# A change to a kernel

A Trainium2 kernel in raw Bass. Each change is traced through the code before it is run; then its result is given, and at the end why.

## The inputs

From the reference program:

~~~python
kernel_name = 'mk_adaln_d2_jaxref_r8_19e8a1'
~~~

The reference program's inputs, by name, type and shape:

~~~text
L0_attn_x: float32 [1, 2048, 128]
L0_attn_ln_w: float32 [4, 128]
L0_attn_ln_b: float32 [4, 128]
L0_attn_log_dt: float32 [4, 128]
L0_attn_A_re_log: float32 [4, 128, 32]
L0_attn_A_im: float32 [4, 128, 32]
L0_attn_C_re: float32 [4, 128, 32]
L0_attn_C_im: float32 [4, 128, 32]
L0_attn_D_skip: float32 [4, 128]
L0_attn_W_out: float32 [4, 256, 128]
L0_attn_b_out: float32 [4, 256]
L0_ffn_P_w: float32 [64, 128]
L0_ffn_U1: float32 [12, 64]
L0_ffn_U2: float32 [12, 64]
L0_ffn_U3: float32 [12, 64]
L0_ffn_W1: float32 [12, 512, 128]
L0_ffn_W2: float32 [12, 128, 512]
L0_ffn_b2: float32 [12, 128]
L0_c: float32 [1, 128]
L0_wmod: float32 [128, 768]
L1_attn_Wq: float32 [128, 128]
L1_attn_Wf: float32 [128, 128]
L1_attn_Wi: float32 [128, 128]
L1_attn_Wo: float32 [128, 128]
L1_ffn_wqkv: float32 [2, 128, 1536]
L1_ffn_q_scale: float32 [2, 64]
L1_ffn_k_scale: float32 [2, 64]
L1_ffn_wo: float32 [2, 512, 128]
L1_ffn_ln_g: float32 [2, 128]
L1_ffn_ln_b: float32 [2, 128]
L1_ffn_w1: float32 [2, 128, 682]
L1_ffn_b1: float32 [2, 682]
L1_ffn_w2: float32 [2, 341, 128]
L1_ffn_b2: float32 [2, 128]
L1_c: float32 [1, 128]
L1_wmod: float32 [128, 768]
~~~

## The kernel

This version passes the check below. Parts that the changes do not touch are left out, as marked.

~~~python
import math
from contextlib import ExitStack
import numpy as np
import concourse.bass as bass
from concourse import mybir
STAGE = "full"
F32 = mybir.dt.float32
ALU = mybir.AluOpType
ACT = mybir.ActivationFunctionType
AX = mybir.AxisListType
P = 128
N_TOK = 2048
TILES = N_TOK // P
BLOCKS = N_TOK // 512
EPS_LN = 1e-5
S4_LAYERS = 4
MODES = 32
GROUPS = P // MODES
HG = P // GROUPS
CHUNK = 64
CHUNKS = N_TOK // CHUNK
LOW = 16
HIGH = CHUNK // LOW
NEAR = LOW + HIGH
ONE = LOW - 2
N_EXP = NEAR + CHUNKS
MAGIC = 1.5 * 2.0 ** 23
# ... lines 28 to 31 left out
PIECE = HG // PIECES
EXPERTS, TOP, HIDDEN, ADDR = 12, 3, 512, 64
# ... lines 34 to 36 left out
DEPTH, HEADS, HEAD_DIM, WINDOW = 2, 8, 64, 64
# ... lines 38 to 42 left out
def rotary_tables():
# ... lines 44 to 49 left out
    scale = base[None, :] ** power[:, None]
# ... lines 51 to 61 left out
class Chain:
# ... lines 63 to 65 left out
    def mark(self, instruction):
        instruction.then_inc(self.semaphore, 1)
# ... lines 68 to 71 left out
    def link(self, instruction):
        self.mark(instruction)
        self.wait()
    def body(self, step, per_step):
        self.start, self.per_step = self.n, per_step
        self.base, self.seen = step * per_step + self.start, 0
        self.n = self.base
# ... lines 79 to 82 left out
def program(nc, dram, out, stage):
    ctx = ExitStack()
    with ctx:
        sems = {}
        def sem(name):
            if name not in sems:
                sems[name] = ctx.enter_context(nc.semaphore(name))
            return sems[name]
        ARENA = 53000
        arena = ctx.enter_context(nc.sbuf_tensor("arena", [P, ARENA], F32))
        bank = [ctx.enter_context(nc.psum_tensor(f"bank{i}", [P, 512], F32)) for i in range(8)]
# ... lines 94 to 103 left out
        def keep(*dims, parts=P):
            at = top[0]
            top[0] += int(np.prod(dims))
            return carve(at, *dims, parts=parts)
        xT = keep(N_TOK)
        hT = keep(N_TOK)
# ... lines 110 to 127 left out
        zu = keep(P, CHUNKS)
# ... lines 129 to 149 left out
        expo = keep(N_EXP)
        exps = keep(2, HG)
        dta = keep(2, HG)
        theta = keep(HG, N_EXP)
        turns = keep(HG, N_EXP)
        sn = keep(HG, N_EXP)
        cosn = keep(HG, N_EXP)
        anc_re = keep(HG, NEAR)
        anc_im = keep(HG, NEAR)
        mag = keep(HG, NEAR)
        tanh = keep(HG)
        r_chunk = keep(HG)
        small = [keep(HG) for _ in range(12)]
# ... lines 163 to 168 stand in the diff
        w2_sb = keep(EXPERTS, HID_CHUNKS, P)
        share1 = keep(EXPERTS, 512)
        share2 = keep(EXPERTS, 512)
# ... lines 172 to 208 left out
        wo_sb = keep(4, P)
# ... lines 210 to 238 left out
        oT = keep(4, 512)
# ... lines 240 to 243 left out
        k_pad = nc.dram_tensor("k_pad", [P, 2 * CHUNK], F32, kind="Internal").ap()
# ... lines 245 to 249 left out
        def ln_pe_tokens(pe, src, written=None, base=0):
# ... lines 251 to 285 left out
        def ln_pool(pool, n):
            pool.wait_ge(sem("ln_aggr"), n * TILES + TILES)
            nc.gpsimd.tensor_tensor(var_eps, mean_var[:, :, 1], eps_col, ALU.add).then_inc(sem("ln_eps"), 1)
            pool.wait_ge(sem("ln_eps"), n + 1)
            nc.gpsimd.tensor_tensor(rstd, var_eps, neg_half, ALU.pow).then_inc(sem("ln_rstd"), 1)
        def ln_act(act, n, out_name, dst, scale, bias):
            for b in range(BLOCKS):
                act.wait_ge(sem("ln_back"), going_back(n) * BLOCKS + b + 1)
                nc.scalar.activation(dst[:, 512 * b:512 * b + 512], bank[4 + b][:, :], ACT.Identity,
                                     bias=bias, scale=scale).then_inc(sem(out_name), 1)
        def s4_dve_angles(dve, G):
            V = nc.vector
            dve.wait_ge(sem("s4_exps"), G + 1)
            V.scalar_tensor_tensor(dta[:, 0, :], exps[:, 1, :], -1.0, exps[:, 0, :], ALU.mult, ALU.mult)
            V.tensor_tensor(dta[:, 1, :], prm[:, 2, :], exps[:, 0, :], ALU.mult).then_inc(sem("s4_dta"), 1)
            dve.wait_ge(sem("s4_dta"), G + 1)
            V.tensor_tensor(mag, dta[:, 0, :].unsqueeze(2).to_broadcast([P, HG, NEAR]),
                            expo[:, 0:NEAR].unsqueeze(1).to_broadcast([P, HG, NEAR]), ALU.mult).then_inc(sem("s4_marg"), 1)
# ... lines 304 to 314 stand in the diff
        def s4_dve_powers(dve, chain, G):
            V = nc.vector
# ... lines 317 to 328 stand in the diff
            link(V.scalar_tensor_tensor(s1, mag[:, :, ONE], 1.0, tanh, ALU.add, ALU.mult))
            link(V.tensor_tensor(s1, s1, cosn[:, :, ONE], ALU.mult))
            link(V.scalar_tensor_tensor(s1, s0, -2.0, s1, ALU.mult, ALU.add))
            e_re, e_im = s1, anc_im[:, :, ONE]
            V.tensor_tensor(s2, e_are, e_are, ALU.mult)
            link(V.tensor_tensor(s3, a_im, a_im, ALU.mult))
            link(V.tensor_tensor(s2, s2, s3, ALU.add))
# ... lines 336 to 348 left out
            V.tensor_tensor(cd_re, s4_, s6, ALU.subtract).then_inc(sem("s4_cd"), 1)
            link(V.tensor_tensor(cd_im, s7, s0, ALU.add))
            dve.wait_ge(sem("s4_cd"), G + 1)
# ... lines 352 to 356 left out
            V.tensor_tensor(c2_re, s3, s4_, ALU.subtract)
            V.tensor_tensor(c2_im, s5, s6, ALU.add).then_inc(sem("s4_coef"), 1)
            dve.wait_ge(sem("s4_coef"), G + 1)
            V.tensor_tensor(four(pow_re), hi(anc_re), lo(anc_re), ALU.mult)
            link(V.tensor_tensor(four(k_re), hi(anc_im), lo(anc_im), ALU.mult))
# ... lines 362 to 377 stand in the diff
            if more:
                s4_dve_angles(dve, L + 1)
            ln_dve_stats(dve, LN_S4 + L)
# ... lines 381 to 383 left out
            for c in range(TILES):
                last = V.scalar_tensor_tensor(z_tok[:, c, :], bank[c // 4][:, (c % 4) * P:(c % 4 + 1) * P], mean_var[:, c, 0:1],
                                              ln_wb[:, 0, :], ALU.subtract, ALU.mult)
# ... lines 387 to 389 left out
            for c in range(TILES):
                for half in range(2):
                    r = slice(CHUNK * half, CHUNK * half + CHUNK)
                    last = V.scalar_tensor_tensor(zu[0:CHUNK, :, 2 * c + half], z_tok[r, c, :], rstd[r, c:c + 1],
                                                  ln_wb[r, 1, :], ALU.mult, ALU.add)
            last.then_inc(sem("s4_z"), 1)
            if more:
                s4_dve_reduce(dve, chain, L + 1)
            for k in range(PIECES):
# ... lines 399 to 404 stand in the diff
            V.tensor_tensor(s_a, in_im, phi_s, ALU.mult)
            V.tensor_tensor(b_im, in_im, phi_c, ALU.mult)
            link(V.tensor_tensor(s_b, in_re, phi_s, ALU.mult))
            V.tensor_tensor(b_re, b_re, s_a, ALU.add)
            link(V.tensor_tensor(b_im, b_im, s_b, ALU.subtract))
            flat = lambda t: t.rearrange("p h c -> p (h c)")
            V.tensor_tensor_scan(flat(s_a), flat(decay), flat(b_re), 0.0, ALU.mult, ALU.add)
            link(V.tensor_tensor_scan(flat(s_b), flat(decay), flat(b_im), 0.0, ALU.mult, ALU.add))
# ... lines 413 to 421 left out
            V.scalar_tensor_tensor(u_im[:, :, 1:CHUNKS], sa_, -1.0, sb_, ALU.mult, ALU.subtract).then_inc(sem("s4_u"), 1)
# ... lines 423 to 427 left out
            for b in range(BLOCKS):
                dve.wait_ge(sem("s4_sig"), L * BLOCKS + b + 1)
                sl = slice(512 * b, 512 * b + 512)
                link(V.scalar_tensor_tensor(glu_sig[:, sl], bank[4 + 2 * (b % 2)][:, :], b_out[:, 0:1],
                                            glu_sig[:, sl], ALU.add, ALU.mult))
                V.tensor_tensor(hT[:, sl], hT[:, sl], glu_sig[:, sl], ALU.add).then_inc(sem("s4_h"), 1)
        def s4_pe_layer(pe, L, first):
# ... lines 435 to 438 left out
            pe.sem_inc(sem("pe_turn"), 1)
            for q in range(HG // 2):
                if q >= 4:
                    pe.wait_ge(sem("s4_back"), L * (HG // 2) + q - 3)
                    pe.sem_inc(sem("pe_turn"), 1)
# ... lines 444 to 448 left out
            for k in range(PIECES):
                pe.wait_ge(sem("s4_back"), L * (HG // 2) + HG // 2 - 3 + k)
                T.matmul(bank[4 + k][0:GROUPS, :], sel[:, 0, :], k_re[:, PIECE * k:PIECE * (k + 1), :], start=True, stop=False)
                T.matmul(bank[4 + k][0:GROUPS, :], sel[:, 1, :], k_im[:, PIECE * k:PIECE * (k + 1), :], start=False, stop=True).then_inc(sem("s4_k_ps"), 1)
# ... lines 453 to 455 left out
            T.matmul(bank[4][0:GROUPS, 0:HG], ident[0:GROUPS, 0:GROUPS], skip, start=False, stop=True).then_inc(sem("s4_k_ps"), 1)
            pe.wait_ge(sem("s4_z"), L + 1)
            pe.sem_inc(sem("pe_turn"), 1)
            for k in range(PIECES):
                for hh in range(PIECE * k, PIECE * (k + 1)):
                    for g in range(GROUPS):
                        last = T.matmul(bank[k][32 * g:32 * g + 32, 2 * MODES * (hh % PIECE):2 * MODES * (hh % PIECE + 1)],
                                        zu[0:CHUNK, HG * g + hh, :], back[:, hh, :, 32 * g:32 * g + 32], start=True, stop=True)
# ... lines 464 to 470 stand in the diff
                    for g in range(GROUPS):
                        last = T.matmul(bank[4 + k][32 * g:32 * g + 32, CHUNK * (hh % PIECE):CHUNK * (hh % PIECE + 1)],
                                        zu[:, HG * g + hh, :], tp[:, HG * g + hh, :], start=True, stop=True)
                last.then_inc(sem("s4_y_ps"), 1)
            pe.wait_ge(sem("s4_y_ps"), (L + 1) * PIECES)
            pe.sem_inc(sem("s4_tp_free"), 1)
            pe.wait_ge(sem("s4_yT"), L + 1)
            for b in range(BLOCKS):
                if b >= 2:
                    pe.wait_ge(sem("s4_h"), L * BLOCKS + b - 1)
                rhs = yT.rearrange("p (i c) -> p c i", c=CHUNKS)[:, 8 * b:8 * b + 8, :]
# ... lines 482 to 484 left out
        def s4_act_magnitudes(act, G):
            A = nc.scalar
            act.wait_ge(sem("s4_prm_in"), G * 16 + 16)
            A.activation(exps, prm[:, 0:2, :], ACT.Exp).then_inc(sem("s4_exps"), 1)
            act.wait_ge(sem("s4_dta"), G + 1)
            A.activation(tanh, dta[:, 0, :], ACT.Tanh, scale=0.5)
            A.activation(r_chunk, dta[:, 0, :], ACT.Exp, scale=float(CHUNK)).then_inc(sem("s4_mag"), 1)
            act.wait_ge(sem("s4_marg"), G + 1)
            A.activation(mag, mag, ACT.Exp).then_inc(sem("s4_mag"), 1)
        def s4_act_sines(act, G):
            A = nc.scalar
# ... lines 496 to 501 stand in the diff
                s4_act_magnitudes(act, L + 1)
            for q in range(HG // 2):
                act.wait_ge(sem("s4_back_ps"), L * (HG // 2) + q + 1)
                A.activation(back[:, 2 * q:2 * q + 2], bank[4 + q % 4][0:CHUNK, :].rearrange("p (a b c) -> p a b c", a=2, b=2), ACT.Copy).then_inc(sem("s4_back"), 1)
            for k in range(PIECES):
                act.wait_ge(sem("s4_k_ps"), L * (PIECES + 1) + k + 1)
                src = bank[4 + k][0:GROUPS, :].rearrange("p (a b) -> p a b", a=PIECE)
                A.activation(k_rows[:, PIECE * k:PIECE * (k + 1), 0:CHUNK - 1], src[:, :, 1:CHUNK], ACT.Copy).then_inc(sem("s4_k_rows"), 1)
# ... lines 510 to 515 stand in the diff
                act.wait_ge(sem("s4_y_ps"), L * PIECES + k + 1)
                A.activation(y_act.rearrange("p i h -> p h i")[:, PIECE * k:PIECE * (k + 1), :],
                             bank[4 + k][:, :].rearrange("p (h i) -> p h i", i=CHUNK)[:, :, ::-1],
                             ACT.Gelu_apprx_tanh).then_inc(sem("s4_y"), 1)
            act.wait_ge(sem("s4_yT"), L + 1)
            for b in range(BLOCKS):
                act.wait_ge(sem("s4_glu_ps"), L * BLOCKS + b + 1)
                A.activation(glu_sig[:, 512 * b:512 * b + 512], bank[5 + 2 * (b % 2)][:, :],
                             ACT.Sigmoid, bias=b_out[:, 1:2]).then_inc(sem("s4_sig"), 1)
        def s4_pool_powers(pool, chain, G):
            G_ = nc.gpsimd
            pool.wait_ge(sem("s4_anchors"), G + 1)
            G_.tensor_tensor(four(pow_im), hi(anc_re), lo(anc_im), ALU.mult)
            chain.link(G_.tensor_tensor(four(k_im), hi(anc_im), lo(anc_re), ALU.mult))
            G_.tensor_tensor(pow_im, pow_im, k_im, ALU.add).then_inc(sem("s4_pow_im"), 1)
# ... lines 531 to 536 stand in the diff
        g_x, g_y = (y.rearrange("p a b -> p (a b)")[:, 0:HG * CHUNKS].rearrange("p (h c) -> p h c", c=CHUNKS) for y in (theta, turns))
        def s4_layer_loads(sp, L):
            for dst, name in ((skip, "skip"), (ln_wb, "ln_wb"), (w_out, "w_out"), (b_out, "b_out")):
                sp.dma_start(dst, dram[name][L]).then_inc(sem("s4_layer_in"), 16)
        def s4_sp_layer(sp, L, more):
# ... lines 542 to 544 left out
            def turn():
                sp.sem_inc(sem("sp_turn"), 1)
# ... lines 547 to 549 left out
            for ri, src in ((0, pow_re), (1, pow_im)):
                for g in range(GROUPS):
                    at = CHUNK + MODES * ri
                    sp.dma_start(tp[at:at + MODES, HG * g:HG * (g + 1), :], src[32 * g:32 * g + 32]).then_inc(sem("s4_pow_moved"), 16)
# ... lines 554 to 560 left out
            sp.dma_start(k_pad[:, 0:CHUNK].rearrange("(g h) m -> g h m", g=GROUPS), k_rows).then_inc(sem("s4_k_out"), 16)
            sp.wait_ge(sem("s4_k_out"), k_out)
            turn()
            for g in range(GROUPS):
                src = bass.AP(tensor=k_pad.tensor, offset=g * HG * 2 * CHUNK, ap=[[1, CHUNK], [2 * CHUNK, HG], [1, CHUNK]])
# ... lines 566 to 575 stand in the diff
                s4_layer_loads(sp, L + 1)
        def moe_act(act):
            A = nc.scalar
            ln_act(act, LN_B, "lnB_out", hT, one_plus[:, 4:5], mod[:, 3:4])
            act.wait_ge(sem("moe_shifted"), 1)
            A.activation(weight, logit, ACT.Exp).then_inc(sem("moe_exp"), 1)
            with act.Fori(0, BLOCKS) as b:
                for m in range(HID_CHUNKS):
                    act.wait_ge(sem("moe_h"), b * HID_CHUNKS + m + 1)
                    A.activation(hid[:, m, :], bank[m][:, :], ACT.Gelu).then_inc(sem("moe_hid"), 1)
        def moe_dve(dve, link):
# ... lines 587 to 592 left out
            wide = [P, groups, EXPERTS]
# ... lines 594 to 609 left out
            V.tensor_tensor(g3(logit), g3(logit), top8[:, :, 0:1].to_broadcast(wide), ALU.subtract).then_inc(sem("moe_shifted"), 1)
# ... lines 611 to 619 left out
            V.tensor_tensor(g3(weight), g3(weight), total.unsqueeze(2).to_broadcast(wide), ALU.mult).then_inc(sem("moe_weight"), 1)
# ... lines 621 to 624 left out
        def moe_dve_blocks(dve, chain):
            V = nc.vector
            for name in ("moe_share_free1", "moe_share_free2", "moe_x_free", "moe_x"):
                dve.sem_inc(sem(name), 1)
            with dve.Fori(0, BLOCKS) as b:
# ... lines 630 to 632 left out
                for e in range(EXPERTS):
                    V.tensor_tensor(x_exp[:, e, :], hT[:, bass.ts(b, 512)], share1[:, e, :], ALU.mult).then_inc(sem("moe_xe"), 1)
                dve.wait_ge(sem("moe_xe"), b * EXPERTS + EXPERTS)
                dve.sem_inc(sem("moe_share_free1"), 1)
                dve.wait_ge(sem("moe_share_in2"), b * 16 + 16)
                for e in range(EXPERTS):
# ... lines 639 to 641 left out
                    if e:
                        dve.wait_ge(sem("moe_y_read"), b * EXPERTS + e + 1)
                        if e > 1:
                            chain.wait()
                        chain.mark(V.tensor_tensor(y_acc, y_acc, part, ALU.add))
                dve.sem_inc(sem("moe_share_free2"), 1)
                chain.wait()
                dve.wait_ge(sem("moe_b2_ps"), b + 1)
                chain.link(V.tensor_tensor(y_acc, y_acc, bank[6][:, :], ALU.add))
                V.scalar_tensor_tensor(xT[:, bass.ts(b, 512)], y_acc, gate[:, 5:6], xT[:, bass.ts(b, 512)],
                                       ALU.mult, ALU.add).then_inc(sem("moe_x"), 1)
                dve.wait_ge(sem("moe_x"), b + 2)
            chain.leave(BLOCKS)
        def moe_pe(pe):
# ... lines 656 to 660 left out
            for b in range(BLOCKS):
                pe.wait_ge(sem("lnB_out"), b + 1)
                T.matmul(bank[b][0:ADDR, :], pw_sb, hT[:, 512 * b:512 * b + 512], start=True, stop=True).then_inc(sem("moe_addr_ps"), 1)
# ... lines 664 to 678 left out
            with pe.Fori(0, BLOCKS) as b:
# ... lines 680 to 687 left out
                pe.sem_inc(sem("moe_x_free"), 1)
# ... lines 689 to 698 left out
        def gla_act(act):
            A = nc.scalar
            ln_act(act, LN_C, "lnC_out", hT, one_plus[:, 7:8], mod[:, 6:7])
            for k in range(8):
                act.wait_ge(sem("gla_max"), k + 1)
                for i in range(4):
                    c, j = 2 * k + i // 2, i % 2
                    last = A.activation(soft[:, c, j, :], bank[k][:, i * P:(i + 1) * P], ACT.Exp,
                                        bias=neg_max[:, c, j:j + 1], accum_out=soft_sum[:, c, j:j + 1])
                last.then_inc(sem("gla_exp"), 1)
            for b in range(BLOCKS):
                act.wait_ge(sem("gla_T_ps"), 2 * b + 2)
                sl = slice(512 * b, 512 * b + 512)
                A.activation(keepT[:, sl], bank[2 * b % 8 + 1][:, :], ACT.Copy)
                A.activation(kT[:, sl], bank[2 * b % 8 + 1][:, :], ACT.Copy, scale=-1.0, bias=1.0).then_inc(sem("gla_k"), 1)
        def gla_dve(dve, link):
# ... lines 715 to 733 left out
            for v in range(LIN_DIM):
                i = v % 2
                for b in range(BLOCKS):
                    dve.wait_ge(sem("gla_v_ps"), BLOCKS * v + b + 1)
                    sl = slice(512 * b, 512 * b + 512)
                    V.tensor_tensor(kv[i][:, sl], bank[b][:, :], kT[:, sl], ALU.mult).then_inc(sem("gla_kv"), 1)
# ... lines 740 to 742 left out
                V.tensor_tensor_scan(state[i], keepT, kv[i], 0.0, ALU.mult, ALU.add).then_inc(sem("gla_state"), 1)
            for b in range(BLOCKS):
                dve.wait_ge(sem("gla_o_ps"), b + 1)
                sl = slice(512 * b, 512 * b + 512)
                V.scalar_tensor_tensor(xT[:, sl], bank[4 + b][:, :], gate[:, 8:9], xT[:, sl], ALU.mult, ALU.add).then_inc(sem("gla_x"), 1)
        def gla_pe(pe):
# ... lines 749 to 765 left out
            def values(v):
                for b in range(BLOCKS):
                    if v:
                        pe.wait_ge(sem("gla_kv"), BLOCKS * (v - 1) + b + 1)
                    T.matmul(bank[b][:, :], wi_sb[:, v, :], hT[:, 512 * b:512 * b + 512], start=True, stop=True).then_inc(sem("gla_v_ps"), 1)
# ... lines 771 to 784 left out
        PROJECTED = ((0, 1, 2), (3, 6, 7))
        def ff_act(act):
            A = nc.scalar
            ln_act(act, LN_D, "lnD_out", hT, one_plus[:, 10:11], mod[:, 9:10])
            with act.Fori(0, DEPTH) as L:
                for c in range(TILES + 1):
                    if c:
                        act.wait_ge(sem("ff_norm2"), L * TILES + c)
                        A.activation(norms[:, c - 1], norms[:, c - 1], ACT.Sqrt).then_inc(sem("ff_norm"), 1)
                    if c < TILES:
# ... lines 795 to 798 left out
                        A.activation(squares[:, 2 * (c % 2)], bank[q][:, :], ACT.Square).then_inc(sem("ff_sq"), 1)
                        A.activation(squares[:, 2 * (c % 2) + 1], bank[k][:, :], ACT.Square).then_inc(sem("ff_sq"), 1)
# ... lines 801 to 803 left out
                        A.activation(v_tok[:, c, :], bank[v][:, :], ACT.Copy).then_inc(sem("ff_v"), 1)
                    if c:
                        for name, dst, bk in (("q", qhT, 4), ("k", khT, 5)):
                            act.wait_ge(sem(f"ff_{name}T_ps"), L * TILES + c)
                            A.activation(dst[:, :, (c - 1) * P:c * P], bank[bk][:, :].rearrange("p (j t) -> p j t", j=4),
                                         ACT.Copy).then_inc(sem(f"ff_{name}T"), 1)
                def exponentials(c):
                    act.wait_ge(sem("at_bias"), L * TILES + c + 1)
                    first = WINDOW if c == 0 else 0
                    for h in range(HEADS):
                        i = HEADS * (c % 2) + h
                        A.activation(scores[:, i, first:KEYS], scores[:, i, first:KEYS], ACT.Exp,
                                     scale=row_scale[:, c % 2, h:h + 1], bias=row_bias[:, c % 2, h:h + 1],
                                     accum_out=row_sum[:, c % 2, h:h + 1]).then_inc(sem("at_exp"), 1)
                exponentials(0)
                for c in range(TILES):
# ... lines 820 to 822 left out
                    A.activation(probsT[:, 4:8, :], bank[4][:, :].rearrange("p (a b) -> p a b", a=4), ACT.Copy).then_inc(sem("at_PT_act"), 1)
                    act.wait_ge(sem("at_o_ps"), L * TILES + c + 1)
                    if c % 4 == 0 and c:
                        act.wait_ge(sem("at_wo_ps"), L * BLOCKS + c // 4)
                    A.activation(oT[0:HEAD_DIM, :, (c % 4) * P:(c % 4 + 1) * P], bank[6][0:HEAD_DIM, :].rearrange("p (j t) -> p j t", j=4),
                                 ACT.Copy).then_inc(sem("at_o_even"), 1)
                for b in range(BLOCKS):
                    act.wait_ge(sem("ln_back"), (LN_FF - S4_LAYERS) * BLOCKS + L * BLOCKS + b + 1)
                    A.activation(nT[:, 512 * b:512 * b + 512], bank[4 + b][:, :], ACT.Identity, bias=cols[:, 8:9],
                                 scale=cols[:, 7:8]).then_inc(sem("ff_nT"), 1)
                n = len(FF_CHUNKS)
                for b in range(BLOCKS):
                    for i, (at, size) in enumerate(FF_CHUNKS):
# ... lines 836 to 839 left out
                        A.activation(ff_g[0:size, k % 2, :], bank[2 * (k % 2) + 1][0:size, :], ACT.Gelu,
                                     bias=cols[0:size, 3 + i:4 + i]).then_inc(sem("ff_gelu"), 1)
        def ff_dve(dve, chain):
# ... lines 843 to 847 left out
            dve.sem_inc(sem("ff_wqkv_free"), 1)
            dve.sem_inc(sem("ff_w_free"), 1)
            dve.sem_inc(sem("ff_tables_free"), 1)
            def shift(name):
                V.memset(sT[HEAD_DIM:P, 0:1], 0.0)
                V.tensor_copy(sT[0:HEAD_DIM, :], hT[0:HEAD_DIM, :])
                V.tensor_copy(sT[HEAD_DIM:P, 1:N_TOK], hT[HEAD_DIM:P, 0:N_TOK - 1]).then_inc(sem(name), 1)
            with dve.Fori(0, DEPTH) as L:
# ... lines 856 to 858 left out
                for c in range(TILES + 1):
                    i = c % 2
                    for j, dst in ((0, q_rot), (1, k_rot)):
                        if c < TILES:
# ... lines 863 to 865 left out
                            src = bank[PROJECTED[i][j]]
# ... lines 867 to 882 left out
                dve.sem_inc(sem("ff_wqkv_free"), 1)
                def maxima(c):
# ... lines 885 to 888 left out
                    for k in range(4):
# ... lines 890 to 892 left out
                        V.tensor_tensor(scores[:, h0:h0 + 3:2, first:KEYS], s2[:, :, first:KEYS],
                                        mask_sb[:, first:KEYS].unsqueeze(1).to_broadcast([P, 2, KEYS - first]),
                                        ALU.add).then_inc(sem("at_s"), 1)
# ... lines 896 to 898 left out
                    V.scalar_tensor_tensor(row_bias[:, i], row_max[:, i], -1.0, row_scale[:, i], ALU.mult, ALU.mult).then_inc(sem("at_bias"), 1)
                def inverse_sums(c):
                    dve.wait_ge(sem("at_exp"), L * HEADS * TILES + HEADS * (c + 1))
# ... lines 902 to 907 stand in the diff
                for c in range(TILES):
# ... lines 909 to 928 stand in the diff
                shift("ff_s2")
                ln_dve(dve, LN_FF + L, ff_norm)
                n = len(FF_CHUNKS)
                for b in range(BLOCKS):
                    for i, (at, size) in enumerate(FF_CHUNKS):
# ... lines 934 to 937 left out
                        V.scalar_tensor_tensor(ff_h[0:size, i, :], bank[2 * (k % 2)][0:size, :], cols[0:size, i:i + 1],
                                               ff_g[0:size, k % 2, :], ALU.add, ALU.mult).then_inc(sem("ff_act"), 1)
                    dve.wait_ge(sem("ff_y_ps"), L * BLOCKS + b + 1)
                    sl = slice(512 * b, 512 * b + 512)
                    V.scalar_tensor_tensor(hT[:, sl], bank[4 + b % 2][:, :], cols[:, 6:7], hT[:, sl], ALU.add, ALU.add).then_inc(sem("ff_x"), 1)
                dve.wait_ge(sem("ff_x"), L * BLOCKS + BLOCKS)
                dve.sem_inc(sem("ff_w_free"), 1)
            chain.leave(DEPTH)
            for b in range(BLOCKS):
                sl = slice(512 * b, 512 * b + 512)
                V.scalar_tensor_tensor(xT[:, sl], hT[:, sl], gate[:, 11:12], xT[:, sl], ALU.mult, ALU.add).then_inc(sem("x_ff"), 1)
        def ff_pe(pe):
# ... lines 950 to 954 left out
            with pe.Fori(0, DEPTH) as L:
# ... lines 956 to 980 left out
                def score(c):
                    first = WINDOW if c == 0 else 0
                    for k in range(4):
                        for i in range(2):
# ... lines 985 to 987 left out
                            r = slice(64 * i, 64 * i + 64)
                            last = T.matmul(bank[bk][:, KEYS * slot + first:KEYS * (slot + 1)], qhT[r, k, c * P:(c + 1) * P],
# ... lines 990 to 995 stand in the diff
                    last.then_inc(sem("at_PT_ps"), 1)
                pe.wait_ge(sem("ff_qT"), L * TILES + TILES)
# ... lines 998 to 1001 left out
                for c in range(TILES):
                    at = HEADS * (c % 2)
# ... lines 1004 to 1012 stand in the diff
                    pe.wait_ge(sem("at_PT_dve"), L * 2 * TILES + 2 * c + 1)
                    turn_probs(c, 4, own[4:8])
                    pe.wait_ge(sem("at_PT_dve"), L * 2 * TILES + 2 * c + 2)
# ... lines 1016 to 1021 stand in the diff
                        cols_ = slice(m * P, (m + 1) * P)
                        even, odd = bank[6][0:HEAD_DIM, cols_], bank[7][HEAD_DIM:P, cols_]
                        T.matmul(even, v_tok[:, c, P * m:P * m + HEAD_DIM], probsT[:, 2 * m, :], start=True, stop=(c == 0))
                        last = T.matmul(odd, v_tok[:, c, P * m + HEAD_DIM:P * (m + 1)], probsT[:, 2 * m + 1, :], start=True, stop=(c == 0))
                        if c:
# ... lines 1027 to 1038 stand in the diff
                n = len(FF_CHUNKS)
                pe.wait_ge(sem("ff_nT"), L * BLOCKS + BLOCKS)
                for b in range(BLOCKS):
                    rhs = nT[:, 512 * b:512 * b + 512]
                    for i, (at, size) in enumerate(FF_CHUNKS):
# ... lines 1044 to 1058 left out
        def _(sp):
# ... lines 1060 to 1064 left out
            sp.dma_start(expo, dram["expo"].to_broadcast([P, N_EXP])).then_inc(sem("s4_consts_in"), 16)
            sp.wait_ge(sem("zero_set"), 1)
            sp.dma_start(k_pad[:, CHUNK:2 * CHUNK], k_im[:, 0, :]).then_inc(sem("s4_zero_out"), 16)
# ... lines 1068 to 1073 left out
            if stage != "s4d":
# ... lines 1075 to 1082 left out
                with sp.Fori(0, BLOCKS) as b:
                    free = sp.snap(b + 1)
                    for r, (dst, name) in enumerate(((share1, "1"), (share2, "2"))):
                        sp.wait_ge(sem("moe_share_free" + name), free)
                        sp.sem_inc(sem("sp_turn"), 1)
# ... lines 1088 to 1093 left out
            if stage == "full":
                sp.wait_ge(sem("gla_x"), BLOCKS)
                sp.dma_start(mask_sb, dram["mask"]).then_inc(sem("ff_consts_in"), 16)
                with sp.Fori(0, DEPTH) as L:
                    one = sp.snap(L + 1)
                    sp.wait_ge(sem("ff_wqkv_free"), one)
                    sp.sem_inc(sem("sp_turn"), 1)
# ... lines 1101 to 1103 left out
                    sp.sem_inc(sem("sp_turn"), 1)
                    sp.dma_start(scaled, dram["tables"]).then_inc(sem("ff_wqkv_in"), 16)
                    sp.wait_ge(sem("ff_w_free"), one)
                    sp.sem_inc(sem("sp_turn"), 1)
                    for dst, name in ((wo_sb, "wo"), (wf1_sb, "wf1"), (wf2_sb, "wf2"), (cols, "cols")):
                        sp.dma_start(dst, dram[name][L]).then_inc(sem("ff_w_in"), 16)
            sp.wait_ge(sem("result"), BLOCKS)
            sp.dma_start(out.rearrange("o (c i) d -> i (o c) d", i=P), ff_norm).then_inc(sem("stored"), 16)
            sp.wait_ge(sem("stored"), 16)
# ... lines 1113 to 1127 stand in the diff
            chain.leave(S4_LAYERS - 1)
            ln_pool(pool, LN_S4 + S4_LAYERS - 1)
            if stage != "s4d":
# ... lines 1131 to 1139 left out
            if stage == "full":
                ln_pool(pool, LN_D)
                with pool.Fori(0, DEPTH) as L:
# ... lines 1143 to 1148 left out
                    for c in range(TILES + 1):
                        if c:
                            pool.wait_ge(sem("ff_inv"), L * TILES + c)
                            chain.wait()
# ... lines 1153 to 1155 left out
                        if c < TILES:
                            i = c % 2
                            pool.wait_ge(sem("ff_rot"), L * 2 * TILES + 2 * c + 1)
                            nc.gpsimd.tensor_tensor(q_rot[:, i], q_rot[:, i], rot_tmp[:, 2 * i], ALU.add).then_inc(sem("ff_q"), 1)
# ... lines 1160 to 1173 left out
                chain.leave(DEPTH)
        @block.scalar
        def _(act):
            act.wait_ge(sem("consts_in"), 48)
            nc.scalar.activation(cond_sig, cond, ACT.Sigmoid).then_inc(sem("cond_sig"), 1)
            act.wait_ge(sem("mod_ready"), 1)
            s4_act_magnitudes(act, 0)
            s4_act_sines(act, 0)
            ln_act(act, LN_A, "lnA_out", hT, one_plus[:, 1:2], mod[:, 0:1])
            with act.Fori(0, S4_LAYERS - 1) as L:
                s4_act_layer(act, L, more=True)
            s4_act_layer(act, S4_LAYERS - 1, more=False)
            if stage != "s4d":
# ... lines 1187 to 1191 left out
            for b in range(BLOCKS):
                act.wait_ge(sem("result_ps"), b + 1)
                nc.scalar.activation(ff_norm[:, 4 * b:4 * b + 4, :], bank[b][:, :].rearrange("p (a b) -> p a b", a=4), ACT.Copy).then_inc(sem("result"), 1)
        @block.vector
        def _(dve):
            chain = Chain(dve, sem("v_chain"))
# ... lines 1198 to 1209 left out
            V.scalar_tensor_tensor(gate, mod_sign, -1.0, mod_abs, ALU.add, ALU.mult).then_inc(sem("mod_ready"), 1)
# ... lines 1211 to 1222 left out
            for b in range(BLOCKS):
                sl = slice(512 * b, 512 * b + 512)
                V.scalar_tensor_tensor(xT[:, sl], hT[:, sl], gate[:, 2:3], xT[:, sl], ALU.mult, ALU.add).then_inc(sem("x_s4"), 1)
# ... lines 1226 to 1233 left out
        def _(pe):
# ... lines 1235 to 1241 left out
            pe.sem_inc(sem("s4_tp_free"), 1)
# ... lines 1243 to 1256 left out
            final, more = {"s4d": ("x_s4", 0), "moe": ("moe_x", 1), "gla": ("gla_x", 0), "full": ("x_ff", 0)}[stage]
            for b in range(BLOCKS):
                pe.wait_ge(sem(final), b + 1 + more)
# ... lines 1260 to 1266 stand in the diff
    from concourse.bass_utils import run_bass_kernel_spmd
    def arr(name):
        return np.ascontiguousarray(inputs[name])
    def modes(a):
        return a.reshape(S4_LAYERS, GROUPS, HG, MODES).transpose(0, 1, 3, 2).reshape(S4_LAYERS, P, HG)
    log_dt = np.repeat(arr("L0_attn_log_dt").reshape(S4_LAYERS, GROUPS, 1, HG), MODES, axis=2)
# ... lines 1273 to 1294 left out
    for i, (at, size) in enumerate(FF_CHUNKS):
# ... lines 1296 to 1299 left out
    for i, (at, size) in enumerate(FF_CHUNKS):
# ... lines 1301 to 1331 left out
~~~

## The check

Each version is built for the chip and then run in the instruction-level simulator with its race detector on. The run must end, and the outputs must be finite and agree with the reference within bounds. A version can fail by a data race, a semaphore race, a deadlock, NaN or inf, wrong values, a read of memory that it has not written, or a refusal by the build. The simulator fills memory that was never written with NaN and refuses most reads of bytes that still belong to an earlier tile.

## Change 1, to the kernel above

~~~diff
--- before.py
+++ after.py
@@ -163,6 +163,7 @@
         g_re = keep(HG, CHUNKS)
         g_im = keep(HG, CHUNKS)
         decay = keep(HG, CHUNKS)
+        ones = keep(CHUNKS - 1)
         u_re, u_im = (glu_sig[:, i * HG * CHUNKS:(i + 1) * HG * CHUNKS].rearrange("p (h c) -> p h c", c=CHUNKS) for i in (0, 1))
         top[0] = phase_base
         w1_sb = keep(EXPERTS, HIDDEN)
@@ -304,11 +305,7 @@
         def s4_dve_reduce(dve, chain, G):
             V = nc.vector
             link = chain.link
-            wide = [P, HG, N_EXP]
-            link(V.tensor_tensor(theta, dta[:, 1, :].unsqueeze(2).to_broadcast(wide),
-                                 expo.unsqueeze(1).to_broadcast(wide), ALU.mult))
-            link(V.tensor_scalar(turns, theta, 1.0 / (2 * math.pi), MAGIC, ALU.mult, ALU.add))
-            link(V.tensor_scalar(turns, turns, MAGIC, None, ALU.subtract))
+            dve.wait_ge(sem("s4_turns"), G + 1)
             for part in (TWO_PI_1, TWO_PI_2, TWO_PI_3):
                 link(V.scalar_tensor_tensor(theta, turns, -part, theta, ALU.mult, ALU.add))
             V.tensor_scalar(theta, theta, 3.1415925, -3.1415925, ALU.min, ALU.max).then_inc(sem("s4_theta"), 1)
@@ -317,12 +314,10 @@
             link = chain.link
             a_im, c_re, c_im = (prm[:, i, :] for i in (2, 3, 4))
             e_are = exps[:, 1, :]
-            dve.wait_ge(sem("s4_sin"), G + 1)
+            dve.wait_ge(sem("s4_sin"), G * 3 + 3)
             dve.wait_ge(sem("s4_mag"), G * 2 + 2)
-            link(V.tensor_tensor(cosn, turns, turns, ALU.mult))
             s0, s1, s2, s3, s4_, s5, s6, s7, cd_re, c2_im, c2_re, cd_im = small
-            link(V.tensor_copy(s0, cosn[:, :, ONE]))
-            link(V.tensor_scalar(cosn, cosn, -2.0, 1.0, ALU.mult, ALU.add))
+            V.tensor_copy(s0, theta[:, :, ONE])
             V.tensor_tensor(anc_re, mag, cosn[:, :, 0:NEAR], ALU.mult)
             V.tensor_tensor(anc_im, mag, sn[:, :, 0:NEAR], ALU.mult).then_inc(sem("s4_anchors"), 1)
             dve.wait_ge(sem("s4_anchors"), G + 1)
@@ -362,16 +357,6 @@
             V.tensor_tensor(pow_re, pow_re, k_re, ALU.subtract).then_inc(sem("s4_pow_re"), 1)
             dve.wait_ge(sem("s4_pow_re"), G + 1)
             V.tensor_tensor(k_re, pow_re, c2_re.unsqueeze(2).to_broadcast([P, HG, CHUNK]), ALU.mult).then_inc(sem("s4_k_re"), 1)
-            cc = [P, HG, CHUNKS]
-            phi_c, phi_s = cosn[:, :, NEAR:N_EXP], sn[:, :, NEAR:N_EXP]
-            c2r, c2i = c2_re.unsqueeze(2).to_broadcast(cc), c2_im.unsqueeze(2).to_broadcast(cc)
-            V.tensor_copy(decay[:, :, 1:CHUNKS], r_chunk.unsqueeze(2).to_broadcast([P, HG, CHUNKS - 1]))
-            V.tensor_tensor(g_re, phi_c, c2r, ALU.mult)
-            V.tensor_tensor(g_im, phi_c, c2i, ALU.mult)
-            V.tensor_tensor(g_x, phi_s, c2i, ALU.mult)
-            link(V.tensor_tensor(g_y, phi_s, c2r, ALU.mult))
-            V.tensor_tensor(g_re, g_re, g_x, ALU.subtract)
-            link(V.tensor_tensor(g_im, g_im, g_y, ALU.add))
         def s4_dve_layer(dve, chain, L, more):
             V = nc.vector
             link = chain.link
@@ -399,6 +384,7 @@
                 dve.wait_ge(sem("s4_in_ps"), L * PIECES + k + 1)
                 last = V.transpose(glu_sig[:, 512 * k:512 * k + 512], bank[k][:, :])
             link(last)
+            dve.wait_ge(sem("s4_phases"), L + 1)
             phi_c, phi_s = cosn[:, :, NEAR:N_EXP], sn[:, :, NEAR:N_EXP]
             in_re, in_im = states[:, :, 0, :], states[:, :, 1, :]
             V.tensor_tensor(b_re, in_re, phi_c, ALU.mult)
@@ -464,7 +450,8 @@
                 last.then_inc(sem("s4_in_ps"), 1)
             pe.wait_ge(sem("s4_toep_in"), L * 16 * PIECES + 16 * PIECES)
             pe.wait_ge(sem("s4_pow_moved"), L * 128 + 128)
-            pe.wait_ge(sem("s4_u_moved"), L * 128 + 128)
+            pe.wait_ge(sem("s4_u_re_moved"), L * 64 + 64)
+            pe.wait_ge(sem("s4_u_im_moved"), L * 64 + 64)
             pe.wait_ge(sem("s4_k_rows"), (L + 1) * (PIECES + 1))
             for k in range(PIECES):
                 for hh in range(PIECE * k, PIECE * (k + 1)):
@@ -496,6 +483,10 @@
             act.wait_ge(sem("s4_theta"), G + 1)
             A.activation(sn, theta, ACT.Sin)
             A.activation(turns, theta, ACT.Sin, scale=0.5).then_inc(sem("s4_sin"), 1)
+            act.wait_ge(sem("s4_sin"), G * 3 + 1)
+            A.activation(theta, turns, ACT.Square).then_inc(sem("s4_sin"), 1)
+            act.wait_ge(sem("s4_sin"), G * 3 + 2)
+            A.activation(cosn, theta, ACT.Copy, scale=-2.0, bias=1.0).then_inc(sem("s4_sin"), 1)
         def s4_act_layer(act, L, more):
             A = nc.scalar
             if more:
@@ -510,6 +501,8 @@
             act.wait_ge(sem("s4_k_ps"), (L + 1) * (PIECES + 1))
             A.activation(k_rows[:, :, CHUNK - 1], bank[4][0:GROUPS, 0:HG], ACT.Copy).then_inc(sem("s4_k_rows"), 1)
             act.wait_ge(sem("s4_u"), L + 1)
+            for g in range(GROUPS):
+                act.dma_start(zu[CHUNK + MODES:P, HG * g:HG * (g + 1), :], u_im[32 * g:32 * g + 32]).then_inc(sem("s4_u_im_moved"), 16)
             if more:
                 s4_act_sines(act, L + 1)
             for k in range(PIECES):
@@ -531,6 +524,28 @@
             pool.wait_ge(sem("s4_coef"), G + 1)
             pool.wait_ge(sem("s4_pow_im"), G + 1)
             G_.tensor_tensor(k_im, pow_im, small[9].unsqueeze(2).to_broadcast([P, HG, CHUNK]), ALU.mult).then_inc(sem("s4_k_im"), 1)
+            cc = [P, HG, CHUNKS]
+            phi_c, phi_s = cosn[:, :, NEAR:N_EXP], sn[:, :, NEAR:N_EXP]
+            c2r, c2i = small[10].unsqueeze(2).to_broadcast(cc), small[9].unsqueeze(2).to_broadcast(cc)
+            G_.tensor_tensor(decay[:, :, 1:CHUNKS], r_chunk.unsqueeze(2).to_broadcast([P, HG, CHUNKS - 1]),
+                             ones.unsqueeze(1).to_broadcast([P, HG, CHUNKS - 1]), ALU.mult)
+            G_.tensor_tensor(g_re, phi_c, c2r, ALU.mult)
+            G_.tensor_tensor(g_im, phi_c, c2i, ALU.mult)
+            G_.tensor_tensor(g_x, phi_s, c2i, ALU.mult)
+            chain.link(G_.tensor_tensor(g_y, phi_s, c2r, ALU.mult))
+            G_.tensor_tensor(g_re, g_re, g_x, ALU.subtract)
+            G_.tensor_tensor(g_im, g_im, g_y, ALU.add).then_inc(sem("s4_phases"), 1)
+        def s4_pool_angles(pool, chain, G):
+            G_ = nc.gpsimd
+            wide = [P, HG, N_EXP]
+            def link(instruction):
+                chain.link(instruction)
+                pool.sem_inc(sem("pool_turn"), 1)
+            pool.wait_ge(sem("s4_dta"), G + 1)
+            link(G_.tensor_tensor(theta, dta[:, 1, :].unsqueeze(2).to_broadcast(wide),
+                                  expo.unsqueeze(1).to_broadcast(wide), ALU.mult))
+            link(G_.tensor_scalar(turns, theta, 1.0 / (2 * math.pi), MAGIC, ALU.mult, ALU.add))
+            G_.tensor_scalar(turns, turns, MAGIC, None, ALU.subtract).then_inc(sem("s4_turns"), 1)
         lo = lambda t: t[:, :, 0:LOW].unsqueeze(2).to_broadcast([P, HG, HIGH, LOW])
         hi = lambda t: t[:, :, LOW:NEAR].unsqueeze(3).to_broadcast([P, HG, HIGH, LOW])
         four = lambda t: t.rearrange("p h (a b) -> p h a b", a=HIGH)
@@ -566,10 +581,8 @@
                 sp.dma_start(tp[0:CHUNK, HG * g:HG * (g + 1), :], src).then_inc(sem("s4_toep_in"), 16)
             sp.wait_ge(sem("s4_u"), one)
             turn()
-            for ri, src in ((0, u_re), (1, u_im)):
-                for g in range(GROUPS):
-                    at = CHUNK + MODES * ri
-                    sp.dma_start(zu[at:at + MODES, HG * g:HG * (g + 1), :], src[32 * g:32 * g + 32]).then_inc(sem("s4_u_moved"), 16)
+            for g in range(GROUPS):
+                sp.dma_start(zu[CHUNK:CHUNK + MODES, HG * g:HG * (g + 1), :], u_re[32 * g:32 * g + 32]).then_inc(sem("s4_u_re_moved"), 16)
             if more:
                 sp.wait_ge(sem("s4_h"), h)
                 turn()
@@ -902,6 +915,10 @@
                     if c >= 2:
                         dve.wait_ge(sem("at_P"), L * TILES + c - 1)
                     V.reciprocal(row_inv[:, c % 2], row_sum[:, c % 2]).then_inc(sem("at_inv"), 1)
+                def attended(b):
+                    dve.wait_ge(sem("at_wo_ps"), L * BLOCKS + b + 1)
+                    sl = slice(512 * b, 512 * b + 512)
+                    V.tensor_tensor(hT[:, sl], hT[:, sl], bank[5][:, :], ALU.add).then_inc(sem("at_h"), 1)
                 maxima(0)
                 maxima(1)
                 inverse_sums(0)
@@ -909,20 +926,18 @@
                     for k, bk, to in ((0, 4, 0), (1, 5, 8)):
                         dve.wait_ge(sem("at_PT_ps"), L * 3 * TILES + 3 * c + k + 1)
                         V.tensor_copy(probsT[:, to:to + 4, :], bank[bk][:, :].rearrange("p (a b) -> p a b", a=4)).then_inc(sem("at_PT_dve"), 1)
+                    if c + 1 < TILES:
+                        inverse_sums(c + 1)
                     if c + 2 < TILES:
                         maxima(c + 2)
-                    if c + 1 < TILES:
-                        inverse_sums(c + 1)
                     dve.wait_ge(sem("at_o_ps"), L * TILES + c + 1)
                     if c % 4 == 0 and c:
                         dve.wait_ge(sem("at_wo_ps"), L * BLOCKS + c // 4)
                     V.tensor_copy(oT[HEAD_DIM:P, :, (c % 4) * P:(c % 4 + 1) * P],
                                   bank[7][HEAD_DIM:P, :].rearrange("p (j t) -> p j t", j=4)).then_inc(sem("at_o_odd"), 1)
-                    if c % 4 == 3:
-                        b = c // 4
-                        dve.wait_ge(sem("at_wo_ps"), L * BLOCKS + b + 1)
-                        sl = slice(512 * b, 512 * b + 512)
-                        V.tensor_tensor(hT[:, sl], hT[:, sl], bank[4][:, :], ALU.add).then_inc(sem("at_h"), 1)
+                    if c % 4 == 0 and c:
+                        attended(c // 4 - 1)
+                attended(BLOCKS - 1)
                 dve.wait_ge(sem("at_h"), L * BLOCKS + BLOCKS)
                 dve.wait_ge(sem("at_o_even"), L * TILES + TILES)
                 dve.sem_inc(sem("ff_tables_free"), 1)
@@ -990,6 +1005,10 @@
                                             khT[r, k, c * P - WINDOW + first:(c + 1) * P], start=True, stop=True)
                             if slot == 1:
                                 last.then_inc(sem("at_s_ps"), 1)
+                def output():
+                    for j in range(4):
+                        last = T.matmul(bank[5][:, :], wo_sb[:, j, :], oT[:, j, :], start=(j == 0), stop=(j == 3))
+                    last.then_inc(sem("at_wo_ps"), 1)
                 def turn_probs(c, bk, pieces):
                     for j, piece in enumerate(pieces):
                         last = T.transpose(bank[bk][:, j * P:(j + 1) * P], piece, ident)
@@ -1004,9 +1023,9 @@
                     own = [probs_own[:, at + h, :] for h in range(HEADS)]
                     before = [probs_before[:, (at + 2 * m) * WINDOW:(at + 2 * m + 2) * WINDOW] for m in range(HEADS // 2)]
                     pe.wait_ge(sem("at_P"), L * TILES + c + 1)
-                    if c % 4 == 0 and c:
+                    turn_probs(c, 4, own[0:4])
+                    if c % 4 == 1 and c > 1:
                         pe.wait_ge(sem("at_h"), L * BLOCKS + c // 4)
-                    turn_probs(c, 4, own[0:4])
                     turn_probs(c, 5, before)
                     if c + 2 < TILES:
                         score(c + 2)
@@ -1016,6 +1035,8 @@
                     if c:
                         pe.wait_ge(sem("at_o_even"), L * TILES + c)
                         pe.wait_ge(sem("at_o_odd"), L * TILES + c)
+                    if c % 4 == 0 and c:
+                        output()
                     for m in range(HEADS // 2):
                         if m == 2:
                             pe.wait_ge(sem("at_PT_act"), L * TILES + c + 1)
@@ -1027,12 +1048,9 @@
                             T.matmul(even, v_low[:, c - 1, HEAD_DIM * m:HEAD_DIM * (m + 1)], probsT[0:WINDOW, 8 + m, :], start=False, stop=True)
                             last = T.matmul(odd, v_tok[HEAD_DIM:P, c - 1, P * m + HEAD_DIM:P * (m + 1)], probsT[WINDOW:P, 8 + m, :], start=False, stop=True)
                     last.then_inc(sem("at_o_ps"), 1)
-                    if c % 4 == 3:
-                        pe.wait_ge(sem("at_o_even"), L * TILES + c + 1)
-                        pe.wait_ge(sem("at_o_odd"), L * TILES + c + 1)
-                        for j in range(4):
-                            last = T.matmul(bank[4][:, :], wo_sb[:, j, :], oT[:, j, :], start=(j == 0), stop=(j == 3))
-                        last.then_inc(sem("at_wo_ps"), 1)
+                pe.wait_ge(sem("at_o_even"), L * TILES + TILES)
+                pe.wait_ge(sem("at_o_odd"), L * TILES + TILES)
+                output()
                 pe.wait_ge(sem("ff_s2"), L + 1)
                 ln_pe_tokens(pe, sT)
                 ln_pe_back(pe, LN_FF + L, ff_norm)
@@ -1113,15 +1131,18 @@
         @block.gpsimd
         def _(pool):
             nc.gpsimd.memset(eps_col, EPS_LN)
+            nc.gpsimd.memset(ones, 1.0)
             nc.gpsimd.memset(neg_half, -0.5).then_inc(sem("p_set"), 1)
             pool.wait_ge(sem("p_set"), 1)
             ln_pool(pool, LN_A)
             chain = Chain(pool, sem("p_chain"))
             pool.wait_ge(sem("s4_consts_in"), 32)
+            s4_pool_angles(pool, chain, 0)
             s4_pool_powers(pool, chain, 0)
             with pool.Fori(0, S4_LAYERS - 1) as L:
-                chain.body(L, 1)
+                chain.body(L, 4)
                 ln_pool(pool, LN_S4 + L)
+                s4_pool_angles(pool, chain, L + 1)
                 pool.wait_ge(sem("s4_pow_moved"), L * 128 + 128)
                 pool.wait_ge(sem("s4_u"), L + 1)
                 s4_pool_powers(pool, chain, L + 1)
@@ -1260,7 +1281,7 @@
                 for t in range(4):
                     last = T.transpose(bank[b][:, t * P:(t + 1) * P], xT[:, (4 * b + t) * P:(4 * b + t + 1) * P], ident)
                 last.then_inc(sem("result_ps"), 1)
-S4_DVE_LINKS = 34
+S4_DVE_LINKS = 26
 FF_DVE_LINKS = 32
 def kernel(**inputs):
     import concourse.bacc as bacc
~~~

### Trace

1. The diff, in order.
- `ones = keep(CHUNKS - 1)`: 31 floats in the S4 region.
- `s4_dve_reduce`: the three `theta`/`turns` ops leave DVE; a wait on `s4_turns` replaces them.
- `s4_dve_powers`: `s4_sin` wait becomes `G * 3 + 3`; `cosn` ops leave; `s0` is copied from `theta`; the block making `decay`, `g_re`, `g_im` leaves.
- `s4_dve_layer`: new wait on `s4_phases`.
- PE: `s4_u_moved` is split into `s4_u_re_moved` and `s4_u_im_moved`.
- ACT: Square and Copy added in the sines; four `u_im` DMAs.
- Pool: the phase block joins the powers; new `s4_pool_angles`.
- SP: only the `u_re` DMAs remain.
- Attention: `wo` output moves from bank 4 to bank 5, one tile later; `attended` and `output` are new; two DVE calls swap.
- Pool main: memset of `ones`, angles calls, `chain.body(L, 4)`. `S4_DVE_LINKS` goes from 34 to 26.

2. Chain counts. DVE loses three links in reduce, three in powers (`cosn` square, `s0` copy, `cosn` affine) and two in the phase block: 34 - 8 = 26, as set. Pool per trip has two links in angles, the `k_im` link and the `g_y` link: 4, as set.

3. `ones` is memset before the `neg_half` memset that raises `p_set`, and Pool waits `p_set`. Its 31 columns match `decay[:, :, 1:CHUNKS]`. All new Pool operands are SBUF, so the PSUM ban does not apply.

4. Sines. For G=0 the two Sin ops raise `s4_sin` to 1 (only the second increments), Square waits 1 and raises 2, Copy waits 2 and raises 3, DVE waits 3. For G=1 the values are 4, 5, 6. `turns` holds sin(theta/2); Square puts its square in `theta`; Copy gives 1 - 2s², the old `cosn`. `s0` takes the squared value from `theta`, as it formerly did from `cosn`. It is read only after the `s4_anchors` wait, whose increment sits on a later DVE op. The value path agrees.

5. Does Pool overwrite `theta` or `turns` too early? `s4_pool_angles(L+1)` waits `s4_dta` at L+2, raised by DVE after it has finished powers(L), which itself followed the ACT sines and the `s0` copy. Pool's own `g_x`, `g_y` reads precede `ln_pool`, which waits on a later Pool completion, `ln_eps`. In the other direction, `g_x` is written after `s4_anchors`, which follows `s4_sin` reaching 3. Ordered.

6. `dta`: Pool reads `dta[:, 1, :]` for G; DVE rewrites it in angles(G+1) after reduce(G) has waited `s4_turns` at G+1. Ordered. `small[9]` and `small[10]` are reread by the phase block, and the next powers comes after DVE's `s4_phases` wait. `cosn` and `sn` are rewritten by ACT only after `s4_u`, which DVE raises after `s4_phases`. `decay`, `g_re`, `g_im` are rewritten by Pool after `pool.wait_ge(sem("s4_u"), L + 1)`. All close.

7. `r_chunk` is the remaining input of the moved block. Its reader was DVE's `tensor_copy`; it is now Pool's `G_.tensor_tensor(decay[:, :, 1:CHUNKS], r_chunk...)`. The writer is ACT in `s4_act_magnitudes`: `A.activation(r_chunk, dta[:, 0, :], ACT.Exp, ...)`. For G=0 the RAW holds: DVE waits `s4_mag` before `s4_anchors`, and Pool waits `s4_anchors`.

8. What orders the write for G=1 after Pool's read for G=0? ACT's layer 0 begins with `s4_act_magnitudes(act, 1)`: it waits `s4_prm_in` at 32, writes `exps`, then waits `s4_dta` at 2 and writes `r_chunk`. DVE raises `s4_dta` to 2 in `s4_dve_angles(dve, 1)`, called near the top of `s4_dve_layer`. Formerly the read sat earlier on that same DVE queue, so the `s4_dta` increment covered it. Now DVE's wait for Pool is `dve.wait_ge(sem("s4_phases"), L + 1)`, far below the angles, after the reduce and the transposes.

9. Could a left-out wait, such as the one guarding the `prm` reload on SP, supply the order? After the `decay` op Pool raises only `p_chain` and `s4_phases` before it reaches `ln_pool`; `s4_k_im` is on the instruction before `decay`. `s4_phases` is new, so any wait on it would be in the diff, and the only one is DVE's late wait. `p_chain` serves Pool's own chain. `ln_pool` waits `ln_aggr`, fed by `ln_dve_stats`, which follows angles(1) on DVE; the angles need ACT's `exps`, so a reload waiting on that LayerNorm would have deadlocked the passing version. No hidden route from the `decay` read to ACT's write remains.

10. Does time separate them anyway? After `s4_coef` and `s4_pow_im`, Pool runs a `k_im` multiply of HG × 64 elements, then `decay` over HG × 31. DVE meanwhile does `pow_re`, `k_re`, then angles. The engines run in parallel; the Trainium skill's overview states that they synchronise only through semaphores. The pair is unordered in each repetition G=0..2 whatever the timing, and a detector of missing order reports it.

11. U moves. The `u_im` DMAs go to partitions 96..127 of `zu` and `u_re` to 64..95, four DMAs of 16 on each semaphore; PE waits `L * 64 + 64` on both. ACT issues after `s4_u`. The overlay `glu_sig` is rewritten first by ACT's Gelu, through `y_act`, after `s4_y_ps`; PE waits for both moves before the matmuls that raise it. Closed.

12. Attention. At c=4 PE waits `at_PT_dve` for both copies, so bank 5 is drained before `output()` writes it. DVE at c=4 copies `oT` after `at_wo_ps` 1, then `attended(0)` raises `at_h` to 1; PE at c=5 waits for 1 before `turn_probs(c, 5, before)`. At c=13 the wait is 3, raised by DVE at c=12. The last output runs after the loop, and `attended(3)` matches it. `inverse_sums(c + 1)` before `maxima(c + 2)` needs exponentials(c+1), whose bias maxima(c+1) gave a trip earlier. No cycle appears among the printed lines.

13. Weighing. Counts, values and the bank move hold. One fault stands: ACT's rewrite of `r_chunk` for the next layer has no order against Pool's `decay` read of the present one. It is met in layer 0, ahead of attention. The forecast is a data race in SBUF; doubt remains only over whether the detector reports a pair separated by luck of timing.

Verdict before the run: it fails with a data race (chance of passing: 12 in 100).

### Result

The version failed with a data race.

~~~text
RaceCondition: Single-core race (core 0)
WRITE(arena) without proper synchronization with prior op READ(arena) which is Pool instruction #18, but this WRITE is only synchronized with Pool instructions through #16.
Prior Instruction I-321 :  PL TensorTensor out=[dt.float32@arena_set+51269:[[53000, 128], [32, 32], [1, 31]]] in=[dt.float32@arena_set+48804:[[53000, 128], [1, 32], [0, 31]], dt.float32@arena_set+52292:[[53000, 128], [0, 32], [1, 31]]] op=AluOpType.mult 
Current Instruction I-837 : ACT Activation out=[dt.float32@arena_set+48804:[[53000, 128], [1, 32]]] in=[dt.float32@arena_set+40132:[[53000, 128], [1, 32]], 0, 64, 0] func=ActivationFunctionType.Exp  update:S[s4_mag]++1
~~~

## Trying a fix

Step 8 found it: Pool's I-321 is the `decay` multiply reading `r_chunk` at 48804, Pool instruction #18; ACT's I-837 rewrites those columns, knowing Pool only through #16. ACT must wait for `s4_phases` at `L + 1` before the next layer's magnitudes.

~~~diff
--- before.py
+++ after.py
@@ -491,4 +491,5 @@
             A = nc.scalar
             if more:
+                act.wait_ge(sem("s4_phases"), L + 1)
                 s4_act_magnitudes(act, L + 1)
             for q in range(HG // 2):
~~~

`s4_phases` is raised by Pool's last phase operation, after the `decay` read, so ACT's rewrite is ordered behind it in every repetition. Pool's phases for layer L need only sines and magnitudes that ACT issued earlier, so no cycle appears. The next increment follows ACT's new wait through `s4_exps` and `s4_dta`, so the count is safe. The remaining risk is a second fault in left-out lines, the `u_im` moves or attention; a pass is likelier. Chance of passing: 80 in 100.

The patched version passed the check.

The pass bears out the missing order; the patched version was not run on a chip. The patch cures the fault but orders more than needed: `exps`, `tanh` and, through `s4_exps`, DVE's next angles now also follow `s4_phases`, an overlap given up. A guarded wait just before the `r_chunk` write would be narrower. "need only sines and magnitudes" is false: the phases also need `s4_coef`, raised by DVE. That DVE raises it ahead of its next angles, so that the new wait closes no cycle, rests on the place of the `s4_dve_powers` call, which is left out; the run shows that no deadlock arose.

## Why change 1 failed

The deciding rule is in the Trainium skill's architecture overview: engines run in parallel and synchronise only through semaphores. Before the change the reader was DVE's `tensor_copy`, earlier on the queue that raises `s4_dta`, so ACT's wait on that semaphore covered the read. A chip may therefore build `decay` from the next layer's values.

The trace in hindsight. Steps 7 to 9 decided it and hold in their conclusions. Step 8 is inexact in naming `s4_phases` as DVE's wait for Pool: `s4_dve_reduce(dve, chain, L + 1)` waits `s4_turns` before it, and Pool raises that after the phase block. That wait also comes after the angles, so the conclusion stands. Steps 5 and 6 lean on the place of the powers call, which is left out, but powers needs `s4_sin`, and the sines follow `s4_u`, which is enough for step 6. For step 5, Pool itself waits `s4_coef` before it reaches the next angles, and DVE raises that after the sines and the `s0` copy. The result settles step 13's doubt: the detector does report the pair. The patched version keeps the attention and `u_im` changes, so the closures of steps 11 and 12 stand in the simulator.

To carry over. When a read moves to another engine while its buffer's next writer stays, check that some wait ahead of the write can pass only after the read on the new engine, directly or through other engines; a semaphore from the old engine's queue covers the read only if that engine first waited for it.
